# A change to a kernel

A Trainium2 kernel in raw Bass. Each change is traced through the code before it is run; then its result is given, and at the end why.

## The inputs

The reference program's inputs, by name, type and shape:

~~~text
L0_attn_a_x: float32 [8, 256, 128]
L0_attn_a_in_proj_w: float32 [4, 512, 128]
L0_attn_a_conv_w: float32 [4, 256, 4]
L0_attn_a_conv_b: float32 [4, 256]
L0_attn_a_x_proj_w: float32 [4, 40, 256]
L0_attn_a_dt_proj_w: float32 [4, 256, 8]
L0_attn_a_dt_proj_b: float32 [4, 256]
L0_attn_a_A_log: float32 [4, 256, 16]
L0_attn_a_D: float32 [4, 256]
L0_attn_a_out_proj_w: float32 [4, 128, 256]
L0_attn_b_w_qkv: float32 [384, 128]
L0_attn_b_b_qkv: float32 [384]
L0_attn_b_w_proj: float32 [128, 128]
L0_attn_b_b_proj: float32 [128]
L0_attn_b_pos_independent: float32 [32, 2]
L0_ffn_w_gate: float32 [352, 128]
L0_ffn_w_up: float32 [352, 128]
L0_ffn_w_down: float32 [128, 352]
~~~

## The kernel

This version passes the check below. Parts that the changes do not touch are left out, as marked.

~~~python
from contextlib import ExitStack
import numpy as np
import concourse.bass as bass
from concourse import mybir
P = 128
F32 = mybir.dt.float32
BF16 = mybir.dt.bfloat16
U32 = mybir.dt.uint32
ALU = mybir.AluOpType
ACT = mybir.ActivationFunctionType
AX = mybir.AxisListType.X
BATCH, SEQ, DIM = 8, 256, 128
TOKENS = BATCH * SEQ
TILES = TOKENS // P
DEPTH, STATE, CONV, RANK = 4, 16, 4, 8
INNER = 2 * DIM
HALVES = INNER // P
BANK = 512
# ... lines 19 to 23 left out
CH_TILES = 4
CH = CH_TILES * P
CHUNKS = TILES // CH_TILES
# ... lines 27 to 30 left out
HEADS, HD = 16, 8
STRIPS = 4
HGROUPS = HEADS // STRIPS
STRIP = P // STRIPS
# ... lines 35 to 42 left out
        self.sem, self.names = sem, names.split()
# ... lines 44 to 47 left out
    def wait(self, eng, step, turn=0):
        eng.wait_ge(self.sem, self.value(step, turn))
def need(eng, sem, value):
    if not isinstance(value, int) or value > 0:
        eng.wait_ge(sem, value)
class Core:
    def __init__(self, nc, ctx):
# ... lines 55 to 63 left out
        self.one = self.sb("one", [P, 1])
# ... lines 65 to 67 left out
        self.ring = ctx.enter_context(nc.psum_tensor("ring", [P, 4 * BANK], F32))
        self.acc = ctx.enter_context(nc.psum_tensor("acc", [P, 4 * BANK], F32))
    def sb(self, name, shape, dt=F32, ctx=None):
        return (ctx or self.ctx).enter_context(self.nc.sbuf_tensor(name, shape, dt))
    def sem(self, name):
        return self.ctx.enter_context(self.nc.semaphore(name))
    def steps(self, name, names):
        return Steps(self.sem(name), names)
class LayerNorm:
    def __init__(self, core, tag):
        self.core = core
        self.dve = core.steps(f"{tag}_norm_vector", "stats moments normed")
        self.act = core.steps(f"{tag}_norm_scalar", "log rstd")
    def vector(self, v):
# ... lines 82 to 91 left out
        for t in range(TILES):
            last = nc.vector.tensor_scalar(c.normed[:, t, :], c.resid[:, t, :], c.meanvar[:, t, 0:1],
                                           c.rstd[:, t:t + 1], ALU.subtract, ALU.mult)
# ... lines 95 to 101 left out
PAIRS = BATCH // 2
PT = 2 * SEQ
NPAIR = DEPTH * PAIRS
SUBS = 16
SG = 4
NSUB = NPAIR * SUBS
HALF = P // 2
CHAN = CONV + 3 + STATE
CB, DTB, DSKIP, ALOG = CONV, CONV + 1, CONV + 2, CONV + 3
XP_COLS = 64
C_ROW, B_ROW = 16, 32
DECAYS, HIDS = 4, 3
class Ring:
    def __init__(self, core, banks):
        self.banks = banks
        self.s_full = core.sem("ring_bank_filled")
        self.s_act, self.s_dve = core.sem("ring_bank_read_by_scalar"), core.sem("ring_bank_read_by_vector")
        self.order, self.nth, self.reader = [], {}, {}
        for n in range(-1, NPAIR + 1):
# ... lines 121 to 125 left out
    def plan(self, n):
        def use(kind, m):
            if 0 <= m < NPAIR:
# ... lines 129 to 132 left out
        use("xp", n + 1), use("dt0", n + 1), use("dt1", n + 1), use("bt0", n + 1), use("bt1", n + 1)
# ... lines 134 to 137 left out
    def by_vector(self, use):
        return use[0] == "out" and use[1] >= (DEPTH - 1) * PAIRS
    def bank(self, kind, n):
        at = self.nth[kind, n] % 2
        return self.banks[:, at * BANK:(at + 1) * BANK]
    def wait_free(self, t, kind, n):
        at = self.nth[kind, n] - 2
        if at >= 0:
            self.wait_read(t, *self.order[at])
    def wait_filled(self, eng, kind, n):
        eng.wait_ge(self.s_full, self.nth[kind, n] + 1)
# ... lines 149 to 155 stand in the diff
    with ExitStack() as stage:
        def sb(name, shape, dt=F32):
            return core.sb(name, shape, dt, stage)
        cur = sb("cur", [P, BATCH, SEQ])
        xpad = sb("xpad", [P, HALVES, 2, SEQ + CONV - 1])
        ident_pair = sb("ident_pair", [P, HALF])
        mask = sb("mask", [P, HALF, SG])
        wxi = sb("wxi", [P, 2, INNER])
        diag_cw = sb("diag_cw", [P, 2, HALVES, CONV, HALF])
        wz = sb("wz", [P, 2, INNER])
        wx = sb("wx", [P, 2, HALVES, XP_COLS])
        wd = sb("wd", [P, 2, INNER])
        wo = sb("wo", [P, 2, HALVES, DIM])
        ch = sb("ch", [P, 2, HALVES, CHAN])
        a_exp = sb("a_exp", [P, HALVES, STATE])
        a_neg = sb("a_neg", [P, 2, HALVES, STATE])
        diag_d = sb("diag_d", [P, 2, HALVES, HALF])
        u = sb("u", [P, 2, HALVES, PT])
        gate = sb("gate", [P, 2, HALVES, PT])
        delta = sb("delta", [P, 2, HALVES, PT])
# ... lines 176 to 182 stand in the diff
        decay = sb("decay", [P, DECAYS, SG, SEQ])
        hid = sb("hid", [P, HIDS, SG, SEQ])
        prod = sb("prod", [P, 2, HALVES, SG, PT])
        yg = sb("yg", [P, HALVES, PT])
        sem = core.sem
        s_const, s_set, s_mask = sem("ident_loaded"), sem("pads_set"), sem("mask_set")
        s_x = [sem(f"x{p}_loaded") for p in range(PAIRS)]
        s_w, s_wxi, s_chan = sem("weights_loaded"), sem("in_proj_loaded"), sem("channels_loaded")
        s_taps, s_diag, s_aexp, s_aneg = sem("tap_diagonals"), sem("skip_diagonal"), sem("a_exp"), sem("a_neg")
        s_stats, s_mom, s_log0, s_rstd, s_norm = (sem(f"mamba_{n}") for n in ("stats", "moments", "logvar", "rstd", "normed"))
        s_turn, s_cur0 = sem("x_turned"), sem("x_first")
        s_scr = sem("c_rows_stored")
# ... lines 195 to 200 stand in the diff
        x_t = x.rearrange("b (c p) d -> p (b c) d", p=P)
        W_LOADS = 6
        def seqs(p):
            return slice(2 * p, 2 * p + 2)
        def tiles(p):
            return slice(4 * p, 4 * p + 4)
        def lay(n):
            return n // PAIRS
        def sub(k):
# ... lines 210 to 212 left out
        def last_layer(n):
            return lay(n) == DEPTH - 1
        def times_u(eng, unit, n):
# ... lines 216 to 221 left out
            dst = du[:, :, :, :].rearrange("p h e (q j r) -> p (h e) q j r", q=2, j=2)
            for q in range(2):
                last = unit.tensor_tensor(dst[:, :, q], left[:, :, q], right[:, :, q], ALU.mult)
            last.then_inc(s_du, 1)
        with nc.Block(no_gpsimd_drain=True) as block:
            @block.sync
            def _(sp):
                def weights(la):
                    b = la % 2
                    sp.dma_start(wxi[:, b, :], w_xi[la]).then_inc(s_wxi, 16)
                    sp.dma_start(ch[:, b, :, :], chan[la]).then_inc(s_chan, 16)
                    sp.dma_start(wx[:, b, :, :], w_xp[la]).then_inc(s_w, 16)
                    for e in range(2):
                        sp.dma_start(wd[e * HALF:e * HALF + RANK, b, :], w_dt[la]).then_inc(s_w, 16)
                    sp.dma_start(wz[:, b, :], w_z[la]).then_inc(s_w, 16)
                    sp.dma_start(wo[:, b, :, :], w_out[la]).then_inc(s_w, 32)
                def c_store(n):
                    ring.wait_read(sp, "xp", n)
                    for e in range(2):
                        at = e * HALF + C_ROW
                        for q in range(2):
# ... lines 243 to 268 stand in the diff
                    t.wait_ge(s_norm, p + 1)
                    for i in range(4):
                        last = nc.tensor.transpose(core.acc[:, p * BANK + i * P:p * BANK + (i + 1) * P], core.normed[:, 4 * p + i, :], ident[:, :])
                    last.then_inc(s_turn, 1)
                def xi(n, h):
                    kind, b = f"xi{h}", lay(n) % 2
                    ring.wait_free(t, kind, n)
                    t.wait_ge(s_wxi, (lay(n) + 1) * 16)
                    if n < PAIRS:
                        t.wait_ge(s_cur0, n + 1)
                    else:
                        ring.wait_read(t, "out", n - PAIRS)
                    nc.tensor.matmul(ring.bank(kind, n), wxi[:, b, h * P:(h + 1) * P], cur[:, seqs(n % PAIRS), :],
                                     start=True, stop=True).then_inc(ring.s_full, 1)
                def conv(n, taps):
                    if taps[0] == 0:
# ... lines 285 to 287 left out
                        t.wait_ge(s_taps, lay(n) + 1)
                    for k in taps:
                        for i in range(2):
                            rows = slice(i * HALF, (i + 1) * HALF)
                            for h in range(HALVES):
                                last = nc.tensor.matmul(ring.bank(f"conv{i}", n)[h * HALF:(h + 1) * HALF, :], diag_cw[rows, lay(n) % 2, h, k, :],
                                                        xpad[rows, h, :, k:k + SEQ], start=(k == 0), stop=(k == CONV - 1))
                            if k == CONV - 1:
                                last.then_inc(ring.s_full, 1)
                def z(n, i):
                    kind, b = f"z{i}", lay(n) % 2
                    ring.wait_free(t, kind, n)
                    t.wait_ge(s_w, (lay(n) + 1) * W_LOADS * 16)
                    nc.tensor.matmul(ring.bank(kind, n), wz[:, b, i * P:(i + 1) * P], cur[:, seqs(n % PAIRS), :],
                                     start=True, stop=True).then_inc(ring.s_full, 1)
                def xp(n):
                    ring.wait_free(t, "xp", n)
                    t.wait_ge(s_w, (lay(n) + 1) * W_LOADS * 16)
                    ring.wait_read(t, "conv1", n)
                    out = ring.bank("xp", n)
                    for h in range(HALVES):
                        for e in range(2):
                            last = nc.tensor.matmul(out[e * HALF:(e + 1) * HALF, 0:SEQ], wx[:, lay(n) % 2, h, :],
                                                    u[:, n % 2, h, e * SEQ:(e + 1) * SEQ], start=(h == 0), stop=(h == HALVES - 1))
                    last.then_inc(ring.s_full, 1)
                def bt(n):
                    for e in range(2):
                        ring.wait_free(t, f"bt{e}", n)
                        ring.wait_read(t, "xp", n)
                        at = slice(e * HALF + B_ROW, e * HALF + B_ROW + STATE)
                        for q in range(2):
                            last = nc.tensor.transpose(ring.bank(f"bt{e}", n)[:, q * STATE:(q + 1) * STATE], bc[at, n % 2, q * P:(q + 1) * P],
                                                       ident[at, at])
                        last.then_inc(ring.s_full, 1)
                def dt(n):
# ... lines 323 to 325 left out
                    for h in range(HALVES):
                        for e in range(2):
                            at = slice(e * HALF, e * HALF + RANK)
                            last = nc.tensor.matmul(ring.bank(f"dt{e}", n)[:, h * SEQ:(h + 1) * SEQ], wd[at, lay(n) % 2, h * P:(h + 1) * P],
# ... lines 330 to 342 left out
                def out(n):
                    ring.wait_free(t, "out", n)
                    t.wait_ge(s_gated, n + 1)
                    b = lay(n) % 2
# ... lines 347 to 351 left out
                            for i in range(HALVES):
                                last = nc.tensor.matmul(ring.bank("out", n)[:, c * P:(c + 1) * P], yg[:, i, c * P:(c + 1) * P], wo[:, b, i, :],
                                                        start=(i == 0), stop=(i == HALVES - 1))
                    last.then_inc(ring.s_full, 1)
                def inject(K):
                    if K >= NSUB:
                        return
                    n, (g, h, e) = K // SUBS, sub(K % SUBS)
                    need(t, s_scan, K - 1)
# ... lines 361 to 367 stand in the diff
                            at = j * BANK + q * HALF * SG
                            last = nc.tensor.matmul(inj[:, K % 2, at:at + HALF * SG], du_t[rows, n % 2, e, q * INNER + h * P:q * INNER + (h + 1) * P],
                                                    b_diag[rows, K // 4 % 2, e * 2 + q, :], start=True, stop=True)
                    last.then_inc(s_inj, 1)
                def skip(n):
                    need(t, s_gated, n)
                    t.wait_ge(s_diag, lay(n) + 1)
                    ring.wait_read(t, "conv1", n)
                    for i in range(2):
                        rows = slice(i * HALF, (i + 1) * HALF)
                        for h in range(HALVES):
                            last = nc.tensor.matmul(y[h * HALF:(h + 1) * HALF, i * BANK:(i + 1) * BANK], diag_d[rows, lay(n) % 2, h, :],
                                                    u[rows, n % 2, h, :], start=True, stop=False, skip_group_check=True)
                    last.then_inc(s_skip, 1)
                def add_states(G, part):
                    if part == 0:
                        t.wait_ge(s_prod, 4 * G + 4)
                    for s in (2 * part, 2 * part + 1):
                        for i in range(2):
                            rows = slice(i * HALF, (i + 1) * HALF)
                            for h in range(HALVES):
                                last = nc.tensor.matmul(y[h * HALF:(h + 1) * HALF, i * BANK:(i + 1) * BANK], ident[rows, rows],
                                                        prod[rows, G % 2, h, s, :], start=False, stop=(G % 4 == 3 and s == SG - 1),
# ... lines 391 to 403 left out
                bt(0)
# ... lines 405 to 410 left out
                t.wait_ge(s_cur0, PAIRS)
                inject(0)
                inject(1)
                for n in range(NPAIR):
                    for k in range(SUBS):
                        K = n * SUBS + k
                        inject(K + 2)
                        G, part = K // 4, k % 4
                        if part < 2 and K >= 4:
                            if k == 4 and part == 0:
                                skip(n)
                            add_states(G - 1, part)
                        if n + 1 < NPAIR:
# ... lines 424 to 427 left out
                            if k == 5:
                                bt(n + 1)
# ... lines 430 to 436 left out
                        if n + 2 < NPAIR and k in (10, 11):
                            xi(n + 2, k - 10)
                        if n + 2 < NPAIR and k in (14, 15):
                            conv(n + 2, range(2 * (k - 14), 2 * (k - 13)))
                for part in range(2):
                    add_states(NPAIR * 4 - 1, part)
                out(NPAIR - 1)
            @block.scalar
            def _(a):
# ... lines 446 to 450 left out
                def first_copy(p):
                    a.wait_ge(s_turn, p + 1)
                    src = core.acc[:, p * BANK:(p + 1) * BANK].rearrange("p (b t) -> p b t", b=2)
                    nc.scalar.activation(cur[:, seqs(p), :], src, ACT.Copy).then_inc(s_cur0, 1)
                def a_rates(la):
# ... lines 456 to 459 left out
                    nc.scalar.activation(a_neg[:, b], a_exp[:, :, :], ACT.Copy, scale=-1.0).then_inc(s_aneg, 1)
                def read_xi(n):
                    for h in range(HALVES):
# ... lines 463 to 466 left out
                        src = ring.bank(kind, n).rearrange("p (b t) -> p b t", b=2)
                        nc.scalar.activation(xpad[:, h, :, CONV - 1:], src, ACT.Copy).then_inc(ring.s_act, 1)
                def silu_u(n):
                    for h in range(HALVES):
                        kind = f"conv{h}"
                        if h == 0:
                            need(a, s_skip, n - 1)
                            need(a, s_du, n - 1)
                        ring.wait_filled(a, kind, n)
                        nc.scalar.activation(u[:, n % 2, h, :], ring.bank(kind, n), ACT.Silu,
                                             bias=ch[:, lay(n) % 2, h, CB:CB + 1]).then_inc(ring.s_act, 1)
                def silu_gate(n):
                    ring.wait_read(a, "z1", n)
                    nc.scalar.activation(gate[:, n % 2], gate[:, n % 2], ACT.Silu).then_inc(s_gate, 1)
                def read_xp(n):
                    if n >= 2:
                        a.wait_ge(s_scr, 64 * (n - 1))
                    ring.wait_filled(a, "xp", n)
# ... lines 485 to 495 stand in the diff
                        ring.wait_filled(a, kind, n)
                        for h in range(HALVES):
                            last = nc.scalar.activation(delta[:, n % 2, h, e * SEQ:(e + 1) * SEQ], ring.bank(kind, n)[:, h * SEQ:(h + 1) * SEQ],
                                                        ACT.Identity, bias=ch[:, lay(n) % 2, h, DTB:DTB + 1])
                        last.then_inc(ring.s_act, 1)
                def softplus(n):
                    a.wait_ge(s_clamp, n + 1)
                    nc.scalar.activation(soft[:, :, :], soft[:, :, :], ACT.Exp).then_inc(s_exp, 1)
                    a.wait_ge(s_exp, n + 1)
                    nc.scalar.activation(soft[:, :, :], soft[:, :, :], ACT.Ln, bias=core.one[:, :]).then_inc(s_log, 1)
                def read_z(n):
                    for i in range(2):
                        kind = f"z{i}"
                        need(a, s_gated, n - 1)
                        ring.wait_filled(a, kind, n)
                        nc.scalar.activation(gate[:, n % 2, i, :], ring.bank(kind, n), ACT.Copy).then_inc(ring.s_act, 1)
                def read_out(n):
                    ring.wait_filled(a, "out", n)
                    src = ring.bank("out", n).rearrange("p (b t) -> p b t", b=2)
                    nc.scalar.activation(cur[:, seqs(n % PAIRS), :], src, ACT.Copy).then_inc(ring.s_act, 1)
                def read_dut(n):
                    for e in range(2):
                        kind = f"dut{e}"
                        need(a, s_inj, (n - 1) * SUBS)
                        ring.wait_filled(a, kind, n)
                        nc.scalar.activation(du_t[:, n % 2, e, :], ring.bank(kind, n), ACT.Copy).then_inc(ring.s_act, 1)
                def decays(K):
                    if K >= NSUB:
                        return
                    n, (g, h, e) = K // SUBS, sub(K % SUBS)
                    if K % SUBS == 0:
                        a.wait_ge(s_delta, n + 1)
                        a.wait_ge(s_aneg, lay(n) + 1)
                    need(a, s_scan, K - DECAYS + 1)
                    for s in range(SG):
                        at = g * SG + s
                        last = nc.scalar.activation(decay[:, K % DECAYS, s, 1:], delta[:, n % 2, h, e * SEQ + 1:(e + 1) * SEQ], ACT.Exp,
                                                    scale=a_neg[:, lay(n) % 2, h, at:at + 1])
                    last.then_inc(s_dec, 1)
# ... lines 535 to 557 left out
                for n in range(NPAIR):
                    for k in range(SUBS):
                        K = n * SUBS + k
                        decays(K + 3)
                        if k == 0:
                            if n + 1 < NPAIR:
# ... lines 564 to 566 left out
                        if n + 1 < NPAIR:
# ... lines 568 to 580 left out
                        if k == 11 and n + 2 < NPAIR:
                            read_xi(n + 2)
                        if k == 12 and n % PAIRS == 1 and lay(n) + 1 < DEPTH:
                            a_rates(lay(n) + 1)
            @block.vector
            def _(v):
                nc.vector.memset(core.eps[:, :], LN_EPS).then_inc(s_set, 1)
                nc.vector.memset(core.one[:, :], 1.0).then_inc(s_set, 1)
# ... lines 589 to 599 left out
                def first_norm(p):
                    v.wait_ge(s_mom, p + 1)
                    v.wait_ge(s_rstd, p + 1)
                    for i in range(4 * p, 4 * p + 4):
                        last = nc.vector.tensor_scalar(core.normed[:, i, :], core.resid[:, i, :], core.meanvar[:, i, 0:1],
                                                       core.rstd[:, i:i + 1], ALU.subtract, ALU.mult)
                    last.then_inc(s_norm, 1)
                def clamp(n):
                    ring.wait_read(v, "dt1", n)
                    need(v, s_delta, n)
# ... lines 610 to 613 left out
                def scans(K):
                    v.wait_ge(s_inj, K + 1)
                    v.wait_ge(s_dec, K + 1)
                    need(v, s_prod, K - HIDS + 1)
                    rows = inj[:, K % 2, :].rearrange("p (t s) -> p s t", s=SG)
                    for s in range(SG):
                        last = nc.vector.tensor_tensor_scan(hid[:, K % HIDS, s, :], decay[:, K % DECAYS, s, :], rows[:, s, :], 0.0,
                                                            ALU.mult, ALU.add)
                    last.then_inc(s_scan, 1)
                def gating(n):
# ... lines 624 to 627 left out
                    nc.vector.tensor_tensor(yg[:, :, :].rearrange("p h t -> p (h t)"), y, gate[:, n % 2].rearrange("p h t -> p (h t)"),
                                            ALU.mult).then_inc(s_gated, 1)
                def add_out(n):
                    ring.wait_filled(v, "out", n)
                    at = core.resid[:, tiles(n % PAIRS), :].rearrange("p t d -> p (t d)")
# ... lines 633 to 636 left out
                nc.vector.tensor_tensor(ident_pair[:, :], ident[:, 0:HALF], ident[:, HALF:P], ALU.add).then_inc(s_mask, 1)
                v.wait_ge(s_mask, 1)
                nc.vector.tensor_copy(mask[:, :, :], ident_pair[:, :].unsqueeze(2).broadcast_to([P, HALF, SG])).then_inc(s_mask, 1)
                for p in range(1, PAIRS):
# ... lines 641 to 645 left out
                for n in range(NPAIR):
                    for k in range(SUBS):
                        K = n * SUBS + k
# ... lines 649 to 651 left out
                        if n + 1 < NPAIR:
# ... lines 653 to 658 left out
                gating(NPAIR - 1)
                add_out(NPAIR - 1)
            @block.gpsimd
            def _(p):
                def layer_weights(la):
                    b = la % 2
                    p.wait_ge(s_chan, 16 * (la + 1))
                    p.wait_ge(s_mask, 2)
                    one = ident_pair[:, :].unsqueeze(1).unsqueeze(1).broadcast_to([P, HALVES, CONV, HALF])
                    taps = ch[:, b, :, 0:CONV].unsqueeze(3).broadcast_to([P, HALVES, CONV, HALF])
                    nc.gpsimd.tensor_tensor(diag_cw[:, b], one, taps, ALU.mult).then_inc(s_taps, 1)
# ... lines 670 to 683 stand in the diff
                    if K % 4 == 0:
                        p.wait_ge(s_crep[g], 16 * (n + 1))
# ... lines 686 to 699 stand in the diff
                            layer_weights(lay(n) + 1)
SILU = "silu_and_others"
HSTEPS = TILES // 2
HCOLS = 2 * FFN
class Rounder:
    def __init__(self, core, sb, tag, blocks, depth=2):
        self.core, self.blocks, self.depth = core, blocks, depth
        self.peak = sb(f"{tag}_peak", [P, depth, blocks])
# ... lines 708 to 711 left out
        self.s_scales = core.steps(f"{core.stage}_{tag}_scales", "max scale inverse below")
        self.s_normal = core.sem(f"{core.stage}_{tag}_normalised")
        self.s_exponent = core.sem(f"{core.stage}_{tag}_exponent")
        self.s_step = core.sem(f"{core.stage}_{tag}_step")
        self.s_round = core.steps(f"{core.stage}_{tag}_rounds", "shifted rounded")
        self.s_dequant = core.sem(f"{core.stage}_{tag}_dequantised")
    def blocked(self, ap):
        return ap.rearrange("p (b k) -> p b k", k=BLK)
    def spread(self, ap):
        return ap.unsqueeze(2).broadcast_to([P, self.blocks, BLK])
    def vector_scales(self, v, src, c):
        nc, i, done = self.core.nc, c % self.depth, self.s_scales
        need(v, self.s_dequant, c - self.depth + 1)
        nc.vector.tensor_reduce(self.peak[:, i, :], src, AX, ALU.max, apply_absolute_value=True).then_inc(done.sem, 1)
        done.wait(v, "max", c)
        nc.vector.tensor_scalar(self.scale[:, i, :], self.peak[:, i, :], 1.0 / 6.0, 1e-12, ALU.mult, ALU.max).then_inc(done.sem, 1)
# ... lines 728 to 730 left out
        nc.vector.tensor_scalar(self.inv[:, i, :], self.inv[:, i, :], BELOW_ONE, None, ALU.mult).then_inc(done.sem, 1)
    def pool_normal(self, p, src, c):
        i = c % self.depth
        self.s_scales.wait(p, "below", c)
        need(p, self.s_dequant, c - self.depth + 1)
        self.core.nc.gpsimd.tensor_tensor(self.blocked(self.value[:, i, :]), src, self.spread(self.inv[:, i, :]),
                                          ALU.mult).then_inc(self.s_normal, 1)
# ... lines 738 to 756 left out
    def pool_dequant(self, p, dst, c):
        i = c % self.depth
        self.s_round.wait(p, "rounded", c)
        self.core.nc.gpsimd.tensor_tensor(dst, self.blocked(self.value[:, i, :]), self.spread(self.scale[:, i, :]),
                                          ALU.mult).then_inc(self.s_dequant, 1)
class Weights:
    def __init__(self, core, sb, tag, w_ffn):
        self.core, self.w_ffn = core, w_ffn
# ... lines 765 to 771 left out
    def load(self, sp):
        sp.dma_start(self.raw[:, :], self.w_ffn).then_inc(self.s_raw, 16)
# ... lines 774 to 782 left out
        nc, ring, acc, ident, deq = self.core.nc, self.core.ring, self.core.acc, self.core.ident, self.deq
# ... lines 784 to 791 left out
    def scalar(self, a):
        nc, core, ring, acc = self.core.nc, self.core, self.core.ring, self.core.acc
        self.pe.wait(a, "transposed")
        nc.scalar.activation(core.wgT[:, :], ring[:, 0:FTILES * P], ACT.Copy).then_inc(self.act.sem, 1)
        nc.scalar.activation(core.wuT[:, :], ring[:, FTILES * P:2 * FTILES * P], ACT.Copy).then_inc(self.act.sem, 1)
        for j in range(FTILES):
            last = nc.scalar.activation(core.wdT[0:FK[j], j, :], acc[0:FK[j], j * P:(j + 1) * P], ACT.Copy)
        last.then_inc(self.act.sem, 1)
def ffn_stage(core, tag, w_ffn=None, attention=None):
    nc, ring, acc, ident = core.nc, core.ring, core.acc, core.ident
    core.stage = tag
    with ExitStack() as stage:
        def sb(name, shape, dt=F32):
            return core.sb(f"{tag}_{name}", shape, dt, stage)
# ... lines 806 to 811 left out
        core.minus_step = sb("minus_step", [P, 1])
        s_set = core.sem(f"{tag}_constants_set")
        s_stats, s_mom, s_log, s_rstd, s_norm = (core.sem(f"{tag}_{n}") for n in ("stats", "moments", "logvar", "rstd", "normed"))
        s_xT, s_gu, s_hT, s_down = (core.sem(f"{tag}_{n}") for n in ("x_transposed", "gate_up", "h_transposed", "down"))
        s_xTc, s_silu, s_hTc = (core.sem(f"{tag}_{n}") for n in ("x_copied", "silu_ready", "h_copied"))
        s_h, s_add = (core.sem(f"{tag}_{n}") for n in ("h_ready", "added"))
        qx = Rounder(core, sb, "x", CH // BLK)
        qh = Rounder(core, sb, "h", HCOLS // BLK, 4)
        weights = Weights(core, sb, tag, w_ffn) if w_ffn is not None else None
        def bank(t, n):
            return t[:, n * BANK:(n + 1) * BANK]
# ... lines 823 to 832 left out
        with nc.Block(no_gpsimd_drain=True) as block:
            @block.sync
            def _(sp):
                if weights:
                    weights.load(sp)
                if attention:
                    attention.load(sp)
            @block.vector
            def _(v):
# ... lines 842 to 849 left out
                def normalise(c):
                    v.wait_ge(s_mom, c + 1)
                    v.wait_ge(s_rstd, c + 1)
                    for i in range(c * CH_TILES, (c + 1) * CH_TILES):
                        last = nc.vector.tensor_scalar(core.normed[:, i, :], core.resid[:, i, :], core.meanvar[:, i, 0:1],
                                                       core.rstd[:, i:i + 1], ALU.subtract, ALU.mult)
# ... lines 856 to 859 left out
                def hidden(k):
                    need(v, qh.s_normal, k - 1)
                    for i in range(2):
                        n = 2 * k + i
                        v.wait_ge(s_silu, n + 1)
                        nc.vector.tensor_tensor(h[:, k % 2, i * FFN:(i + 1) * FFN], silu[:, i, :], up_bank[i][:, 0:FFN],
                                                ALU.mult).then_inc(s_h, 1)
# ... lines 867 to 881 left out
                if weights:
                    weights.vector_scales(v)
                normalise(1)
                x_scales(1)
                if weights:
                    weights.quant.vector_exponent(v, 0)
                normalise(2)
                qx.vector_exponent(v, 1)
                if weights:
                    weights.quant.vector_round(v, 0)
# ... lines 892 to 911 left out
            @block.gpsimd
            def _(p):
                def x_normal(c):
                    qx.pool_normal(p, chunk_blocks(c), c)
                def x_dequant(c):
                    need(p, s_xT, c - 1)
# ... lines 918 to 920 left out
                def h_dequant(k):
                    need(p, s_hT, k - 1)
# ... lines 923 to 925 left out
                if weights:
                    weights.pool_normal(p)
                x_normal(1)
                if weights:
                    weights.pool_dequant(p)
# ... lines 931 to 943 left out
            @block.tensor
            def _(t):
                def turn_x(c):
                    t.wait_ge(qx.s_dequant, c + 1)
                    need(t, s_xTc, c)
# ... lines 949 to 951 left out
                def gate_up(k):
                    c = k // 2
                    t.wait_ge(s_xTc, c + 1)
                    for i in range(2):
                        n = 2 * k + i
                        need(t, s_silu, n - 1)
                        at = xqT[:, c % 2, (n % CH_TILES) * P:(n % CH_TILES + 1) * P]
                        nc.tensor.matmul(gate_bank[i][:, 0:FFN], at, core.wgT[:, 0:FFN], start=True, stop=True)
                        need(t, s_h, n - 1)
                        nc.tensor.matmul(up_bank[i][:, 0:FFN], at, core.wuT[:, 0:FFN], start=True, stop=True).then_inc(s_gu, 1)
                def turn_h(k):
                    t.wait_ge(qh.s_dequant, k + 1)
                    need(t, s_hTc, k)
# ... lines 965 to 969 left out
                def down(k):
                    t.wait_ge(s_hTc, k + 1)
                    need(t, s_add, k)
# ... lines 973 to 978 left out
                if weights:
                    t.wait_ge(s_xTc, 1)
                    weights.tensor(t)
# ... lines 982 to 991 left out
            @block.scalar
            def _(a):
# ... lines 994 to 998 left out
                def copy_x(c):
                    a.wait_ge(s_xT, c + 1)
                    need(a, s_gu, (c - 1) * CH_TILES)
                    nc.scalar.activation(xqT[:, c % 2, :], ring[:, 0:CH], ACT.Copy).then_inc(s_xTc, 1)
                def gate(k):
                    for i in range(2):
                        n = 2 * k + i
                        a.wait_ge(s_gu, n + 1)
                        need(a, s_h, n - 1)
                        nc.scalar.activation(silu[:, i, :], gate_bank[i][:, 0:FFN], ACT.Silu).then_inc(s_silu, 1)
                def copy_h(k):
                    a.wait_ge(s_hT, k + 1)
                    need(a, s_down, k - 1)
                    nc.scalar.activation(hqT[:, k % 2, 0:2, :], bank(acc, 1).rearrange("p (j n) -> p j n", j=2), ACT.Copy)
                    nc.scalar.activation(hqT[0:FK[2], k % 2, 2, :], hT_bank[2][0:FK[2], :], ACT.Copy).then_inc(s_hTc, 1)
# ... lines 1014 to 1021 left out
                if weights:
                    weights.quant.scalar_step(a, 0)
                copy_x(0)
                qx.scalar_step(a, 1)
                if weights:
                    weights.scalar(a)
# ... lines 1028 to 1046 left out
class Banks:
    def __init__(self, core):
        ring, acc = core.ring, core.acc
# ... lines 1050 to 1054 left out
        self.at = {}
# ... lines 1056 to 1062 left out
        self.at[kind, n] = (name, self.uses[name])
        self.uses[name] += 1
    def bank(self, kind, n):
        return self.space[self.at[kind, n][0]]
    def wait_free(self, t, kind, n):
        name, nth = self.at[kind, n]
        need(t, self.s_read[name], nth)
    def fill(self, last, kind, n):
        last.then_inc(self.s_full[self.at[kind, n][0]], 1)
    def wait_filled(self, eng, kind, n):
        name, nth = self.at[kind, n]
        eng.wait_ge(self.s_full[name], nth + 1)
    def read(self, last, kind, n):
        last.then_inc(self.s_read[self.at[kind, n][0]], 1)
    def wait_read(self, eng, kind, n):
        name, nth = self.at[kind, n]
        eng.wait_ge(self.s_read[name], nth + 1)
def iteration(u):
    per, at = 2 * GROUPS // CHUNKS, []
# ... lines 1082 to 1098 left out
        for kind, when in (("x", 2), ("q", 6), ("k", 8)):
# ... lines 1100 to 1102 left out
class AttentionTiles:
    LOADS = 6 + 2 * STRIPS
    def __init__(self, core, w_qkv, w_p, b_qk, b_v, b_p, pos_q, pos_k, mask_in):
# ... lines 1106 to 1110 left out
        self.mask = core.sb("att_mask", [P, P])
# ... lines 1112 to 1114 left out
        self.plain = [(self.wqkv[:, :, :], w_qkv), (self.wp[:, :], w_p), (self.bqk[:, :], b_qk),
                      (self.bv[:, :], b_v.unsqueeze(0).broadcast_to([P, DIM])),
                      (self.bp[:, :], b_p.unsqueeze(0).broadcast_to([P, DIM])), (self.mask[:, :], mask_in)]
        assert len(self.plain) + 2 * STRIPS == self.LOADS
    def load(self, sp):
        for dst, src in self.plain:
            sp.dma_start(dst, src).then_inc(self.s_load, 16)
        for a in range(2):
            for j in range(STRIPS):
                count = self.pos[a].shape[1]
                rows = slice(j * STRIP + HD, j * STRIP + HD + count)
                src = self.pos[a][j].unsqueeze(1).broadcast_to([count, CHUNKS, HGROUPS * CH])
                sp.dma_start(self.qk[rows, a].rearrange("p c g b n -> p c (g b n)"), src).then_inc(self.s_load, 16)
    def wait(self, eng):
        eng.wait_ge(self.s_load, self.LOADS * 16)
def attention_stage(core, tiles):
    nc, ident = core.nc, core.ident
    qk = tiles.qk
    with ExitStack() as stage:
        def sb(name, shape, dt=F32):
            return core.sb(f"att_{name}", shape, dt, stage)
# ... lines 1136 to 1146 left out
        sem = core.sem
# ... lines 1148 to 1164 left out
        with nc.Block(no_gpsimd_drain=True) as block:
            @block.sync
            def _(sp):
                for c in range(CHUNKS):
                    for a, kind in enumerate("qk"):
                        banks.wait_read(sp, kind, c)
                        for j in range(STRIPS):
                            dst = qk[j * STRIP:j * STRIP + HD, a, c].rearrange("p g b n -> p g (b n)")
                            sp.dma_start(dst, dense[j * STRIP:(j + 1) * STRIP, a, :]).then_inc(s_strip, 16)
            @block.tensor
            def _(t):
# ... lines 1176 to 1236 left out
                def mix(g):
# ... lines 1238 to 1243 left out
                    for c in range(2):
                        for j in range(STRIPS):
                            rows = slice(j * STRIP, j * STRIP + HD + 1)
                            v = vals[:, 2 * b + c, hg * STRIPS + j, :]
                            pT = probs[:, g % 3, j, :]
                            if c == 0:
                                nc.tensor.matmul(om[rows, 0:SEQ], v, pT[:, 0:SEQ], start=True, stop=False, skip_group_check=True)
                            else:
                                last = nc.tensor.matmul(om[rows, P:SEQ], v, pT[:, SEQ:SPAN], start=False, stop=True, skip_group_check=True)
# ... lines 1253 to 1300 left out
            @block.vector
            def _(v):
# ... lines 1303 to 1310 left out
                def normalise(c):
                    v.wait_ge(s_mom, c + 1)
                    v.wait_ge(s_rstd, c + 1)
                    for i in range(c * CH_TILES, (c + 1) * CH_TILES):
                        last = nc.vector.tensor_scalar(core.normed[:, i, :], core.resid[:, i, :], core.meanvar[:, i, 0:1],
                                                       core.rstd[:, i:i + 1], ALU.subtract, ALU.mult)
                    last.then_inc(s_norm, 1)
                def values(c):
                    banks.wait_filled(v, "v", c)
                    dst = vals[:, chunk(c), :, 0:HD]
                    src = banks.bank("v", c).rearrange("p (t h d) -> p t h d", t=CH_TILES, d=HD)
                    bias = tiles.bv[:, :].rearrange("p (h d) -> p h d", d=HD).unsqueeze(1).broadcast_to([P, CH_TILES, HEADS, HD])
                    banks.read(nc.vector.tensor_tensor(dst, src, bias, ALU.add), "v", c)
# ... lines 1324 to 1337 left out
                def normalise_heads(g):
# ... lines 1339 to 1342 left out
                    src = banks.bank("turn", g)[:, 0:SEQ].rearrange("p (c j r) -> p c j r", c=2, j=STRIPS)
                    nc.vector.reciprocal(inv[:, g % 2], src[:, :, :, HD]).then_inc(s_inv, 1)
                    v.wait_ge(s_inv, g + 1)
                    dst = ctx[:, b % 2, :, hg * STRIP:(hg + 1) * STRIP].rearrange("p c (j d) -> p c j d", d=HD)
                    scale = inv[:, g % 2].unsqueeze(3).broadcast_to([P, 2, STRIPS, HD])
                    banks.read(nc.vector.tensor_tensor(dst, src[:, :, :, 0:HD], scale, ALU.mult), "turn", g)
# ... lines 1349 to 1377 left out
            @block.gpsimd
            def _(p):
# ... lines 1380 to 1386 left out
                def out_bias(c):
                    p.wait_ge(s_norm, c + 1)
                    at = core.resid[:, chunk(c), :]
                    nc.gpsimd.tensor_tensor(at, at, tiles.bp[:, :].unsqueeze(1).broadcast_to([P, CH_TILES, DIM]), ALU.add).then_inc(s_bias, 1)
# ... lines 1391 to 1394 left out
                nc.gpsimd.tensor_copy(mask_b[:, :, :], tiles.mask[:, :].unsqueeze(1).broadcast_to([P, 2, P])).then_inc(s_maskb, 1)
# ... lines 1396 to 1400 left out
            @block.scalar
            def _(a):
# ... lines 1403 to 1407 left out
                def copy_x(c):
# ... lines 1409 to 1411 left out
                    banks.read(nc.scalar.activation(xT[:, :], banks.bank("x", c), ACT.Copy), "x", c)
                def add_bias(m, c):
                    kind = ("q", "k")[m]
                    banks.wait_filled(a, kind, c)
                    need(a, s_strip, 2 * STRIPS * 16 * c)
# ... lines 1417 to 1425 left out
                def copy_mixed(g):
# ... lines 1427 to 1429 left out
                    banks.read(nc.scalar.activation(mixed[:, g % 2, :], banks.bank("mix", g)[:, 0:SEQ], ACT.Copy), "mix", g)
                def copy_context(b):
# ... lines 1432 to 1434 left out
                    banks.read(nc.scalar.activation(ctxT[:, :], banks.bank("ctx", b)[:, 0:SEQ], ACT.Copy), "ctx", b)
# ... lines 1436 to 1449 left out
                        if kind == "x":
                            copy_x(n)
                        if kind == "q":
                            add_bias(0, n)
                        if kind == "k":
                            add_bias(1, n)
                        if kind == "ctx":
                            copy_context(n)
def build(nc, x, w_xi, w_z, w_xp, w_dt, w_out, chan, ident_in, w_ffn, w_qkv, w_p, b_qk, b_v, b_p, pos_q, pos_k, mask_in, out, stages=4):
# ... lines 1459 to 1465 stand in the diff
        if stages >= 3:
            attention_stage(core, tiles)
        if stages >= 4:
            ffn_stage(core, "ffn2")
        store_stage(core, out)
def store_stage(core, out):
    s_out = core.sem("output_stored")
    with core.nc.Block() as block:
        @block.sync
        def _(sp):
            sp.dma_start(out.rearrange("b (c p) d -> p (b c) d", p=P), core.resid[:, :, :]).then_inc(s_out, 16)
            sp.wait_ge(s_out, 16)
def mamba_arrays(in_w, conv_w, conv_b, xp_w, dt_w, dt_b, a_log, d_skip, out_w):
    f = np.float32
    w_in = in_w.transpose(0, 2, 1)
    w_xi = np.ascontiguousarray(w_in[:, :, 0:INNER])
    w_z = np.ascontiguousarray(w_in[:, :, INNER:])
    def turned(m):
        return m.reshape(DEPTH, HALVES, 2, HALF, -1).transpose(0, 2, 1, 3, 4).reshape(DEPTH, INNER, -1)
    xp = turned(xp_w.transpose(0, 2, 1)).reshape(DEPTH, 2, P, RANK + 2 * STATE).transpose(0, 2, 1, 3)
    w_xp = np.zeros((DEPTH, P, HALVES, XP_COLS), f)
    w_xp[..., 0:RANK] = xp[..., 0:RANK]
    w_xp[..., B_ROW:B_ROW + STATE] = xp[..., RANK:RANK + STATE]
    w_xp[..., C_ROW:C_ROW + STATE] = xp[..., RANK + STATE:]
    w_dt = np.ascontiguousarray(turned(dt_w).transpose(0, 2, 1))
    w_out = np.ascontiguousarray(out_w.transpose(0, 2, 1).reshape(DEPTH, HALVES, P, DIM).transpose(0, 2, 1, 3))
    chan = np.concatenate([conv_w, turned(conv_b[..., None]), turned(dt_b[..., None]), turned(d_skip[..., None]), turned(a_log)], axis=2)
    chan = np.ascontiguousarray(chan.reshape(DEPTH, HALVES, P, CHAN).transpose(0, 2, 1, 3))
    return {"w_xi": w_xi, "w_z": w_z, "w_xp": w_xp, "w_dt": w_dt, "w_out": w_out, "chan": chan}
# ... lines 1495 to 1501 left out
def attention_arrays(w_qkv, b_qkv, w_proj, b_proj, pos_independent):
# ... lines 1503 to 1511 left out
    at = np.arange(SEQ)[None, :] * freqs[:active, None].astype(np.float32).astype(np.float64)
# ... lines 1513 to 1526 left out
    pos = np.ascontiguousarray(np.broadcast_to(pos[..., None, :], (*pos.shape[:-1], CH_BATCH, SEQ))).reshape(2, STRIPS, STRIP - HD, -1)
    return {
# ... lines 1529 to 1533 left out
        "ident_in": np.eye(P, dtype=np.float32),
    }
def kernel(**inputs):
# ... lines 1537 to 1546 left out
    aps = {n: nc.dram_tensor(f"in_{n}", v.shape, mybir.dt.from_np(v.dtype), kind="ExternalInput").ap() for n, v in arrays.items()}
    out = nc.dram_tensor("out", (BATCH, SEQ, DIM), F32, kind="ExternalOutput").ap()
# ... lines 1549 to 1551 left out
~~~

## The check

Each version is built for the chip and then run in the instruction-level simulator with its race detector on. The run must end, and the outputs must be finite and agree with the reference within bounds. A version can fail by a data race, a semaphore race, a deadlock, NaN or inf, wrong values, a read of memory that it has not written, or a refusal by the build. The simulator fills memory that was never written with NaN and refuses most reads of bytes that still belong to an earlier tile.

## Change 1, to the kernel above

~~~diff
--- before.py
+++ after.py
@@ -149,7 +149,7 @@
     def wait_read(self, eng, kind, n):
         use = (kind, n)
         eng.wait_ge(self.s_dve if self.by_vector(use) else self.s_act, self.reader[use])
-def mamba_stage(core, x, w_xi, w_z, w_xp, w_dt, w_out, chan, ident_in, c_rows):
+def mamba_stage(core, x, w_xi, w_z, w_xp, w_dt, w_out, chan, ident_in, c_rows, diag_rows):
     nc, ident = core.nc, core.ident
     inj = core.acc[:, :].rearrange("p (b n) -> p b n", b=2)
     y = core.ring[:, 0:2 * BANK]
@@ -176,7 +176,7 @@
         soft = sb("soft", [P, HALVES, PT])
         du = sb("du", [P, HALVES, 2, SEQ])
         du_t = sb("du_t", [P, 2, 2, 2 * INNER])
-        b_t = sb("b_t", [P, 2, 4, STATE])
+        b_t = sb("b_t", [P, 2, SG * 4, SG])
         b_diag = sb("b_diag", [P, 2, 4, HALF * SG])
         bc = sb("bc", [P, 2, SEQ])
         c_rep = sb("c_rep", [P, SG, SG, PT])
@@ -195,6 +195,7 @@
         s_crep = [sem(f"c{g}_spread") for g in range(SG)]
         s_gate, s_exp, s_log = sem("gate_ready"), sem("softplus_exp"), sem("softplus_log")
         s_clamp, s_delta, s_du = sem("clamped"), sem("delta_ready"), sem("du_ready")
+        s_zero, s_rows0, s_diag_rows = sem("diagonals_zeroed"), sem("diagonal_rows_zeroed"), sem("diagonal_rows_stored")
         s_bd, s_inj, s_dec, s_scan = sem("b_diagonal"), sem("injected"), sem("decayed"), sem("scanned")
         s_prod, s_sum, s_skip, s_gated = sem("c_times_h"), sem("states_summed"), sem("skip_added"), sem("gated")
         ring = Ring(core, core.ring[:, 2 * BANK:4 * BANK])
@@ -243,26 +244,65 @@
                             dst = c_rows[n % 2, :, e, :].rearrange("s (j q r) -> s q j r", j=2, q=2)[:, q]
                             sp.dma_start(dst, in_time(bc[at:at + STATE, n % 2, :])[:, :, q]).then_inc(s_scr, 16)
                     sp.wait_ge(s_scr, 64 * (n + 1))
-                def c_spread(n):
-                    for g in range(SG):
-                        if n:
-                            sp.wait_ge(s_prod, (n - 1) * SUBS + 4 * g + 4)
-                        rows = c_rows[n % 2, g * SG:(g + 1) * SG].rearrange("s e t -> s (e t)")
-                        sp.dma_start(c_rep[:, g, :, :], rows.unsqueeze(0).broadcast_to([P, SG, PT])).then_inc(s_crep[g], 16)
+                def c_spread(n, g):
+                    if n:
+                        sp.wait_ge(s_prod, (n - 1) * SUBS + 4 * g + 4)
+                    rows = c_rows[n % 2, g * SG:(g + 1) * SG].rearrange("s e t -> s (e t)")
+                    sp.dma_start(c_rep[:, g, :, :], rows.unsqueeze(0).broadcast_to([P, SG, PT])).then_inc(s_crep[g], 16)
+                def b_store(n):
+                    if n >= NPAIR:
+                        return
+                    ring.wait_read(sp, "bt1", n)
+                    if n >= 2:
+                        sp.wait_ge(s_bd, SG * (n - 1) * 16)
+                    z = diag_rows[n % 2]
+                    (row, _), (block, _), (one, _) = z.ap
+                    for j in range(2):
+                        dst = bass.AP(z.tensor, z.offset + j * HALF * row, [[row + SG * one, HALF], [block, SG * 4], [one, SG]])
+                        sp.dma_start(dst, b_t[j * HALF:(j + 1) * HALF, n % 2, :, :]).then_inc(s_diag_rows, 16)
+                def diagonals(G):
+                    if G >= NPAIR * SG:
+                        return
+                    n, g = G // SG, G % SG
+                    sp.wait_ge(s_diag_rows, 32 * (n + 1))
+                    need(sp, s_inj, 4 * (G - 1))
+                    sp.dma_start(b_diag[:, G % 2], diag_rows[n % 2, :, 4 * g:4 * g + 4, :]).then_inc(s_bd, 16)
+                def zero_rows(at):
+                    sp.wait_ge(s_zero, 1)
+                    for i in range(2):
+                        sp.dma_start(diag_rows[at, :, 8 * i:8 * i + 8, :], b_diag[:, :, :, :].rearrange("p k a n -> p (k a) n")).then_inc(s_rows0, 16)
                 sp.dma_start(core.resid[:, tiles(0), :], x_t[:, tiles(0), :]).then_inc(s_x[0], 16)
                 sp.dma_start(ident[:, :], ident_in).then_inc(s_const, 16)
                 weights(0)
                 for p in range(1, PAIRS):
                     sp.dma_start(core.resid[:, tiles(p), :], x_t[:, tiles(p), :]).then_inc(s_x[p], 16)
+                zero_rows(0)
                 c_store(0)
-                c_spread(0)
-                for n in range(NPAIR - 1):
-                    c_store(n + 1)
-                    if n % PAIRS == 0 and lay(n) + 1 < DEPTH:
-                        if n:
-                            ring.wait_filled(sp, "out", n - 1)
-                        weights(lay(n) + 1)
-                    c_spread(n + 1)
+                c_spread(0, 0)
+                sp.wait_ge(s_rows0, 32)
+                b_store(0)
+                c_spread(0, 1)
+                zero_rows(1)
+                sp.wait_ge(s_rows0, 64)
+                diagonals(0)
+                diagonals(1)
+                c_spread(0, 2)
+                c_spread(0, 3)
+                for n in range(NPAIR):
+                    diagonals(4 * n + 2)
+                    if n + 1 < NPAIR:
+                        c_store(n + 1)
+                        c_spread(n + 1, 0)
+                        if n % PAIRS == 0 and lay(n) + 1 < DEPTH:
+                            if n:
+                                ring.wait_filled(sp, "out", n - 1)
+                            weights(lay(n) + 1)
+                    for g in range(1, SG):
+                        diagonals(4 * n + 2 + g)
+                        if g == 1:
+                            b_store(n + 1)
+                        if n + 1 < NPAIR:
+                            c_spread(n + 1, g)
             @block.tensor
             def _(t):
                 def first_turn(p):
@@ -361,7 +401,7 @@
                     if K % SUBS == 0:
                         ring.wait_read(t, "dut1", n)
                     if K % 4 == 0:
-                        t.wait_ge(s_bd, K // 4 + 1)
+                        t.wait_ge(s_bd, (K // 4 + 1) * 16)
                     for q in range(2):
                         for j in range(2):
                             rows = slice(j * HALF, (j + 1) * HALF)
@@ -485,11 +525,13 @@
                     src = ring.bank("xp", n)[:, 0:SEQ].rearrange("p (j q r) -> p j q r", j=2, q=2)
                     nc.scalar.activation(in_time(bc[:, n % 2, :]), src, ACT.Copy).then_inc(ring.s_act, 1)
                 def read_bt(n):
-                    need(a, s_bd, 4 * (n - 1))
+                    if n >= 2:
+                        a.wait_ge(s_diag_rows, 32 * (n - 1))
                     for e in range(2):
                         ring.wait_filled(a, f"bt{e}", n)
-                        nc.scalar.activation(b_t[:, n % 2, 2 * e:2 * e + 2, :].rearrange("p q s -> p (q s)"), ring.bank(f"bt{e}", n)[:, 0:2 * STATE],
-                                             ACT.Copy).then_inc(ring.s_act, 1)
+                        dst = b_t[:, n % 2].rearrange("p (g a) s -> p g a s", g=SG)[:, :, 2 * e:2 * e + 2, :].rearrange("p g q s -> p q g s")
+                        src = ring.bank(f"bt{e}", n)[:, 0:2 * STATE].rearrange("p (q g s) -> p q g s", q=2, s=SG)
+                        nc.scalar.activation(dst, src, ACT.Copy).then_inc(ring.s_act, 1)
                 def read_dt(n):
                     for e in range(2):
                         kind = f"dt{e}"
@@ -670,14 +712,6 @@
                     for h in range(HALVES):
                         last = nc.gpsimd.tensor_scalar(diag_d[:, b, h, :], ident_pair[:, :], ch[:, b, h, DSKIP:DSKIP + 1], None, ALU.mult)
                     last.then_inc(s_diag, 1)
-                def diagonals(G):
-                    n, g = G // 4, G % 4
-                    ring.wait_read(p, "bt1", n)
-                    need(p, s_inj, 4 * (G - 1))
-                    dst = b_diag[:, G % 2].rearrange("p a (t s) -> p a t s", s=SG)
-                    one = mask[:, :, :].unsqueeze(1).broadcast_to([P, 4, HALF, SG])
-                    row = b_t[:, n % 2, :, g * SG:(g + 1) * SG].unsqueeze(2).broadcast_to([P, 4, HALF, SG])
-                    nc.gpsimd.tensor_tensor(dst, one, row, ALU.mult).then_inc(s_bd, 1)
                 def products(K):
                     n, (g, h, e) = K // SUBS, sub(K % SUBS)
                     p.wait_ge(s_scan, K + 1)
@@ -686,14 +720,12 @@
                         need(p, s_sum, K // 4 - 1)
                     at = slice(e * SEQ, (e + 1) * SEQ)
                     nc.gpsimd.tensor_tensor(prod[:, K // 4 % 2, h, :, at], hid[:, K % HIDS, :, :], c_rep[:, g, :, at], ALU.mult).then_inc(s_prod, 1)
+                nc.gpsimd.memset(b_diag[:, :, :, :], 0.0).then_inc(s_zero, 1)
                 layer_weights(0)
-                diagonals(0)
                 for n in range(NPAIR):
                     for k in range(SUBS):
                         K = n * SUBS + k
                         products(K)
-                        if k % 4 == 0 and K // 4 + 1 < NSUB // 4:
-                            diagonals(K // 4 + 1)
                         if k == 8 and n + 1 < NPAIR:
                             times_u(p, nc.gpsimd, n + 1)
                         if k == 11 and n % PAIRS == 1 and lay(n) + 1 < DEPTH:
@@ -1459,7 +1491,8 @@
     with ExitStack() as ctx:
         core = Core(nc, ctx)
         c_rows = nc.dram_tensor("c_rows", (2, STATE, 2, SEQ), F32, kind="Internal").ap()
-        mamba_stage(core, x, w_xi, w_z, w_xp, w_dt, w_out, chan, ident_in, c_rows)
+        diag_rows = nc.dram_tensor("diag_rows", (2, P, SG * 4, HALF * SG), F32, kind="Internal").ap()
+        mamba_stage(core, x, w_xi, w_z, w_xp, w_dt, w_out, chan, ident_in, c_rows, diag_rows)
         tiles = AttentionTiles(core, w_qkv, w_p, b_qk, b_v, b_p, pos_q, pos_k, mask_in)
         if stages >= 2:
             ffn_stage(core, "ffn1", w_ffn, tiles)
~~~

### Trace

1. Hunks in order.
- `mamba_stage` gains `diag_rows`.
- `b_t` goes from `[P, 2, 4, STATE]` to `[P, 2, SG * 4, SG]`.
- New semaphores are `s_zero`, `s_rows0`, `s_diag_rows`. `s_bd` stays one semaphore.
- The sync queue: `c_spread` is split per g, and `b_store`, `diagonals`, `zero_rows` and a new issue order are added. They touch DRAM `diag_rows`, SBUF `b_t`, `b_diag`, `c_rep`.
- `inject`: the wait becomes `(K // 4 + 1) * 16`.
- `read_bt`: new wait on `s_diag_rows`, new layout of `b_t`.
- The Pool `diagonals` and its calls go; a memset of `b_diag` comes.
- `build`: an internal DRAM tensor `(2, P, 16, 256)`.

2. Layout and space. `b_t` holds 2*4*16 = 128 floats per partition before and 2*16*4 = 128 after, so SBUF does not grow. `read_bt` writes index g*4 + 2e + q with source `(q g s)`; both sides have dims [P, 2, 4, 4]. `diagonals` takes rows `4 * g:4 * g + 4`, so slot a = 2e + q, which is what `inject` reads as `e * 2 + q`. This agrees.

3. Does `b_store` address a diagonal? `z.ap` has steps 4096, 256, 1. The destination is offset j*64*4096 with `[[4100, 64], [256, 16], [1, 4]]`. Entry r lands in row j*64 + r at columns 4r to 4r+3 of each of 16 blocks. Last: row 63 of the half, columns 252 to 255, inside 256. The hand-built pattern is on the DRAM side, so the partition rule for SBUF operands is not touched. The source is `[64, 16, 4]`, equal counts. Closed.

4. Are the off-diagonal bytes written first? Pool's memset increments `s_zero`; `zero_rows` waits for 1 and copies `[P, 8, 256]` twice per slot, which covers 16 blocks. `b_store(0)` follows `sp.wait_ge(s_rows0, 32)`. `zero_rows(1)` is issued after that wait, so 32 can only come from slot 0's two copies. `sp.wait_ge(s_rows0, 64)` precedes `diagonals(0)`, so neither the copies' reads of `b_diag` nor slot 1's zeros are open when `b_diag` is overwritten. Closed.

5. `s_diag_rows`. Each `b_store` adds 32. `b_store(1)` is issued in trip n=0 at g=1, after `diagonals(0)` waited for 32. In a middle trip n=5, `b_store(6)` follows `diagonals(22)` and `diagonals(23)`, both of pair 5, which waited for 192 = 32*6. So no two pairs' stores are in flight together, and both the sync waits and ACT's `32 * (n - 1)` can be met only by finished pairs. ACT's wait for n=2 is 32, pair 0's store, the last reader of that `b_t` slot. Closed.

6. Reuse of `diag_rows`. `b_store(n)` waits `s_bd >= SG * (n - 1) * 16`; for n=2 that is 64, groups 0 to 3. The preceding `diagonals(7)` waited `s_inj >= 24`, which required the injections of groups up to 5, themselves behind `s_bd` waits. As far as these two waits go, the reuse is only as good as the wait in `inject`, followed next.

7. Reuse of `b_diag`. `diagonals(G)` writes slot G%2 after `need(sp, s_inj, 4 * (G - 1))`. Slot G%2 was last read by injections 4(G-2) to 4(G-1)-1, so the count 4(G-1) is the right one. For G=0 and G=1 the values are -4 and 0, so `need` issues nothing.

8. What can meet PE's `t.wait_ge(s_bd, (K // 4 + 1) * 16)`? In the prologue the sync engine runs `diagonals(0)` then `diagonals(1)`. For G=1, `s_diag_rows >= 32` is already met and there is no `s_inj` wait. Nothing waits for the first DMA, so both are in flight, each with `.then_inc(s_bd, 16)`. `inject(0)` waits for 16.
Could the first DMA be guaranteed to supply those 16? The Trainium skill's DMA page says a DMA is split over up to 16 engines that finish independently, that the semaphore counts them, and that two DMAs in flight sharing a semaphore let a wait for 16*(k+1) pass before DMA k has landed, because the later one's early completions fill the count. Being on one queue does not help: the same page says completion is not FIFO per issuing engine. For example, 15 increments of group 0 and one of group 1 give 16, while one engine's share of `b_diag[:, 0]` is still missing.
The old Pool form incremented `s_bd` by 1 on completion of a compute instruction, one producer at a time, so a count named a group. With DMA increments it no longer does.

9. Is it confined to the prologue? For G=5, issue needs `s_inj >= 16`, that is, group 3's injections; those show groups 0 to 3, not group 4. DMA 4, issued after `s_inj >= 12`, may still be open, so PE's wait for 80 can be filled from DMA 5. Spacing by c_store and the like makes it rarer but G+1 is not always held for DMA G. The prologue pair is the plain case, with no wait between.

10. The split `c_spread` next. It waits `(n - 1) * SUBS + 4 * g + 4` on `s_prod`, as before, and `s_crep[g]` is one semaphore per g. `c_spread(1, 0)` waits for 4: products 0 to 3, which waited `s_crep[0] >= 16`. Each such semaphore has one DMA in flight. This closes.

11. Deadlock? SP's first blocking items: `s_zero` is Pool's first new instruction; `c_store(0)` waits for xp; `b_store(0)` waits for bt1, which PE fills at `bt(0)` before `inject(0)`. In trip n, group 4n+2 is issued before `c_store(n + 1)`, so PE can reach `bt(n + 1)` at k=5; group 4n+3, needed at k=10, follows `c_spread(n + 1, 0)`, needing 16n+4 products. In trips n=4 and 8 it also follows `ring.wait_filled(sp, "out", n - 1)`; the k at which PE runs `out(n - 1)` is in lines left out, so this point cannot be settled here. Group 4n+4, needed at k=14, follows `c_spread(n + 1, 1)`, needing 16n+8 products, which come from injections already issued. No cycle shows in the printed lines.

12. Weighing. Layout, zeros, `s_diag_rows` and `s_crep` hold. The fault is `s_bd`: two DMAs open on it, `diagonals(0)` and `diagonals(1)`, with PE waiting for 16 in between counts. It is present on every schedule as an unordered pair of increments, at the very first injection. The possible wait on `out` comes later and is unproven. The forecast is that the detector reports a semaphore race on `s_bd`, before any stale data could show as wrong values.

Verdict before the run: it fails with a semaphore race (chance of passing: 9 in 100).

### Result

The version failed with a semaphore race.

~~~text
SemaphoreRace: PE (I-688) waits for semaphore $135 b_diagonal >= 16, which can be met by SP (I-84) (incremented it to 16) and also by SP (I-86) (incremented it to 32): on hardware the wait may pass after either.
~~~

## Trying a fix

Step 8 found this fault. PE (I-688) is `inject(0)`'s wait for 16 on `b_diagonal`; SP (I-84) and (I-86) are `diagonals(0)` and `diagonals(1)`. One semaphore per `b_diag` slot also cures step 9's pairs; `b_store` must then wait on both.

~~~diff
--- before.py
+++ after.py
@@ -197,5 +197,6 @@
         s_clamp, s_delta, s_du = sem("clamped"), sem("delta_ready"), sem("du_ready")
         s_zero, s_rows0, s_diag_rows = sem("diagonals_zeroed"), sem("diagonal_rows_zeroed"), sem("diagonal_rows_stored")
-        s_bd, s_inj, s_dec, s_scan = sem("b_diagonal"), sem("injected"), sem("decayed"), sem("scanned")
+        s_bd = [sem(f"b_diagonal{i}") for i in range(2)]
+        s_inj, s_dec, s_scan = sem("injected"), sem("decayed"), sem("scanned")
         s_prod, s_sum, s_skip, s_gated = sem("c_times_h"), sem("states_summed"), sem("skip_added"), sem("gated")
         ring = Ring(core, core.ring[:, 2 * BANK:4 * BANK])
@@ -255,5 +256,6 @@
                     ring.wait_read(sp, "bt1", n)
                     if n >= 2:
-                        sp.wait_ge(s_bd, SG * (n - 1) * 16)
+                        for i in range(2):
+                            sp.wait_ge(s_bd[i], SG // 2 * (n - 1) * 16)
                     z = diag_rows[n % 2]
                     (row, _), (block, _), (one, _) = z.ap
@@ -267,5 +269,5 @@
                     sp.wait_ge(s_diag_rows, 32 * (n + 1))
                     need(sp, s_inj, 4 * (G - 1))
-                    sp.dma_start(b_diag[:, G % 2], diag_rows[n % 2, :, 4 * g:4 * g + 4, :]).then_inc(s_bd, 16)
+                    sp.dma_start(b_diag[:, G % 2], diag_rows[n % 2, :, 4 * g:4 * g + 4, :]).then_inc(s_bd[G % 2], 16)
                 def zero_rows(at):
                     sp.wait_ge(s_zero, 1)
@@ -402,5 +404,5 @@
                         ring.wait_read(t, "dut1", n)
                     if K % 4 == 0:
-                        t.wait_ge(s_bd, (K // 4 + 1) * 16)
+                        t.wait_ge(s_bd[K // 4 % 2], (K // 8 + 1) * 16)
                     for q in range(2):
                         for j in range(2):
~~~

Group G + 2 is issued only after `s_inj` shows group G's injections, which follow PE's wait, so each count names one group. In `b_store(n)` each semaphore counts 2(n - 1) groups, and the later ones are ordered after those. The patch takes one more semaphore. The remaining risks are a left-out use of `s_bd` and the unproven wait on `out` in trips 4 and 8, which could deadlock. A pass is more likely than not. Chance of passing: 83 in 100.

The patched version passed the check.

The pass confirms that a semaphore for each `b_diag` slot ends the race, and that neither a left-out use of `s_bd` nor the wait on `out` stopped the run; both had been named as risks resting on left-out lines. The patched version was not run on a chip. The patch cures the fault, keeps both prologue DMAs in flight and costs one semaphore. The try says that `b_store` must wait on both semaphores, which is more than the order needs: `diagonals(4n - 1)`, issued just before `b_store(n)`, has waited for `s_inj` to show the injections up to group 4n - 3, and PE waited for the DMAs of those groups before it injected them. The new waits in `b_store` were not tested alone.

## Why change 1 failed

By the Trainium skill's DMA page, engines finish independently, so a later DMA's increments can fill the count of an earlier one on the same semaphore. The result on the chip could be wrong, since PE could read a partly loaded `b_diag[:, 0]`.

Before the change, Pool ran `products(0)` before `diagonals(1)`. It waits for a scan, which waits for an injection, which waits for `s_bd`.

The trace in hindsight. Step 8 decided it. One reason in step 11 does not hold: PE reaches `bt(n + 1)` at k=5 without group 4n+2, since `inject(K + 2)` first needs that group at k=6. Step 9's pair, groups 4 and 5 with PE waiting for 80, follows from the code, but the failing run stopped at 16, so it was not shown. The patched version does not have it, because groups 4 and 5 use different semaphores. Step 11 left open `ring.wait_filled(sp, "out", n - 1)` in trips 4 and 8, resting on left-out lines. The patched version keeps that wait and passed, so it makes no deadlock in the simulator there.

To carry over. When a compute producer that counted by 1 becomes a series of DMAs on one semaphore, check for each wait that every DMA it does not count is ordered after that wait or after the increments that it counts. DMAs that every wait counts together may be in flight together, as the two of one `b_store` are. Two alternating buffers whose DMAs may be in flight together, with a wait for one of them alone, need a semaphore each.
